# Neighbour-list masked attention followed by a top-two mixture-of-experts layer

A Trainium2 kernel in Tile, and a series of changes to it. Each change is traced through the code, then its result is given.

The kernel takes 4096 tokens of width 512 as 32 tiles of 128, normalises them, projects q, k and v to DRAM and lists each tile's neighbour keys; there are eight experts, so `w1` has 8 * 4 = 32 slices. The attention loop then takes one entry of `items` per step: GpSimd gathers `kv` and `mask` rows nine items ahead, TensorE scores and accumulates, ScalarE takes the exponential, and VectorE masks. A finished tile passes through `piece` for k from 1 to 6, and each group of tiles passes through routing jobs, one per step without a k of 1, 3 or 5; their scatters wait in `waiting` and write token rows to `xs_d`. Inside `tc.manual_schedule()` each queue takes the printed order, and the Trainium skill's page "TensorE: Matmul & The Clock Gate" states that the VectorE and GpSimd queues are strict FIFO; semaphores and slots order the engines against each other. A flag in `redo` sends all tokens through a dense recomputation, and the last phase runs the experts over blocks of `xs_d`.

## The inputs

The reference program's inputs, by name, type and shape:

~~~text
x: float32 [4096, 512]
adj: float32 [4096, 4096]
L0_gnn_Wks: float32 [8, 512, 64]
L0_gnn_Wqs: float32 [8, 512, 64]
L0_gnn_Wvs: float32 [8, 512, 64]
L0_gnn_Wo: float32 [8, 64, 512]
L0_ffn_Wg: float32 [512, 8]
L0_ffn_bg: float32 [8]
L0_ffn_W1: float32 [8, 512, 512]
L0_ffn_b1: float32 [8, 512]
L0_ffn_W2: float32 [8, 512, 512]
L0_ffn_b2: float32 [8, 512]
~~~

## The kernel

This version passes the check below. Parts that the changes do not touch are left out, as marked.

~~~python
import math
from contextlib import ExitStack
import concourse.bass as bass
import concourse.tile as tile
from concourse import mybir
from concourse.bass import ts
from concourse.masks import make_identity
from concourse._compat import with_exitstack
F32 = mybir.dt.float32
BF16 = mybir.dt.bfloat16
I32 = mybir.dt.int32
AF = mybir.ActivationFunctionType
ALU = mybir.AluOpType
AX = mybir.AxisListType
PSUM = bass.MemoryType.PSUM
DRAM = bass.MemoryType.DRAM
P = 128
EPS = 1e-5
IDENTITY_BIAS = 0.01
MASK_VAL = 1e16
LISTED = [
    28, 20, 18, 16, 15, 14, 13, 13, 12, 12, 11, 11, 11, 10, 10, 10,
    10, 10, 9, 9, 9, 9, 9, 9, 9, 8, 8, 8, 8, 8, 8, 8,
]
@with_exitstack
def kernel_body(
# ... lines 27 to 36 left out
    bg: bass.AP,
    W1: bass.AP,
    b1: bass.AP,
    W2: bass.AP,
    b2: bass.AP,
    out: bass.AP,
):
    nc = tc.nc
    N, D = x.shape
    H, KD = Wo.shape[0], Wo.shape[1]
    E, _, HID = W1.shape
    DC = D // P
    HC = HID // P
    NT = N // P
    TB = 512
    NTB = N // TB
    TPB = TB // P
    NP = H * KD // P
    KV = 2 * H * KD
    SP, PE = mybir.EngineType.SP, mybir.EngineType.PE
    DIAG = math.exp(IDENTITY_BIAS)
    LOW, HIGH = 1e-25, 1e37
    R = N + P
    NB = (2 * N + E * (P - 1)) // P
    W = D + 4
    listed = [min(n, NT) for n in LISTED]
    at = [sum(listed[:i]) for i in range(NT + 1)]
    const = ctx.enter_context(tc.tile_pool(name="const", bufs=1))
    dram = ctx.enter_context(tc.tile_pool(name="dram", bufs=1, space=DRAM))
    qT_d = dram.tile([P, NP, N], F32, name="qT_d")
    kT_d = dram.tile([P, NP, N], F32, name="kT_d")
    kv_d = dram.tile([N + 1, KV], F32, name="kv_d")
    xs_d = dram.tile([E * R + P, W], F32, name="xs_d")
    adjT_rows = adjT.rearrange("i k q -> (i k) q")
    ident = const.tile([P, P], F32, name="ident")
    make_identity(nc, ident)
    ones = const.tile([P, P], BF16, name="ones")
    nc.vector.memset(ones, 1.0)
    below = const.tile([P, P], BF16, name="below")
# ... lines 76 to 79 left out
    number = const.tile([P, 1], F32, name="number")
    nc.gpsimd.iota(number, pattern=[[0, 1]], base=0, channel_multiplier=1,
                   allow_small_or_imprecise_dtypes=True)
    key_of = const.tile([P, at[NT]], I32, name="key_of")
    mask_of = const.tile([P, at[NT]], I32, name="mask_of")
    longer = const.tile([P, NT], F32, name="longer")
    fine = const.tile([P, NT, 2], F32, name="fine")
    wo = const.tile([P, NP, D], F32, name="wo")
    Q4 = P // 4
    wg = const.tile([P, DC, Q4], F32, name="wg")
    nc.vector.memset(wg, 0.0)
    bg_sb = const.tile([P, E], F32, name="bg_sb")
    gather4 = const.tile([P, E], F32, name="gather4")
# ... lines 93 to 95 left out
    start_e = const.tile([P, E], F32, name="start_e")
    nc.gpsimd.iota(start_e, pattern=[[R, E]], base=0, channel_multiplier=0,
                   allow_small_or_imprecise_dtypes=True)
    before = const.tile([P, E, E], F32, name="before")
    nc.vector.memset(before, 0.0)
    for e in range(1, E):
        nc.vector.memset(before[:, e, :e], 1.0)
    kth = const.tile([P, 2, E], F32, name="kth")
    nc.vector.memset(kth[:, 0], 0.0)
    nc.vector.memset(kth[:, 1], 1.0)
    ids = const.tile([P, NT], F32, name="ids")
    nc.gpsimd.iota(ids, pattern=[[P, NT]], base=0, channel_multiplier=1,
                   allow_small_or_imprecise_dtypes=True)
    count = const.tile([P, E], BF16, name="count")
    nc.vector.memset(count, 0.0)
    nth = const.tile([P, NB], F32, name="nth")
    nc.gpsimd.iota(nth, pattern=[[1, NB]], base=0, channel_multiplier=0,
                   allow_small_or_imprecise_dtypes=True)
    full = const.tile([P, NT], F32, name="full")
    nc.gpsimd.iota(full, pattern=[[P, NT]], base=0, channel_multiplier=0,
                   allow_small_or_imprecise_dtypes=True)
    first = const.tile([P, NB], F32, name="first")
    table = const.tile([1, 2 * NB + E], I32, name="table")
    redo = const.tile([1, 1], I32, name="redo")
    def mean_var(pool, mv, xin, name):
        stats = pool.tile([P, nc.vector.BN_STATS_DIM], F32, tag="stats", name=f"stats_{name}")
        nc.vector.bn_stats(stats, xin)
        nc.vector.bn_aggr(mv[:, :2], stats)
    def inverse_root(mv):
        m, v, r, t = (mv[:, :, j] for j in range(4))
        nc.vector.tensor_scalar_add(v, v, EPS)
        nc.vector.tensor_scalar(
            r.bitcast(I32), v.bitcast(I32), -0.5, float(0x5F3759DF), op0=ALU.mult, op1=ALU.add
        )
        for _ in range(3):
            nc.vector.scalar_tensor_tensor(t, r, -0.5, r, op0=ALU.mult, op1=ALU.mult)
            nc.vector.tensor_mul(t, t, v)
            nc.vector.scalar_tensor_tensor(r, t, 1.5, r, op0=ALU.add, op1=ALU.mult)
        nc.vector.scalar_tensor_tensor(t, m, -1.0, r, op0=ALU.mult, op1=ALU.mult)
    def normalize(dst, xin, mv):
        nc.scalar.activation(dst, xin, AF.Identity, bias=mv[:, 3:4], scale=mv[:, 2:3])
    def transposed(psum, dst, src, name, tag="pt"):
        pt = psum.tile([P, DC, P], F32, tag=tag, name=f"pt_{name}")
        for c in range(DC):
            nc.tensor.transpose(pt[:, c, :], src[:, ts(c, P)], ident)
        nc.scalar.copy(dst, pt)
    C = N // P
    G = 4
    NX = C + 3
    CHUNK = 14
    with tc.tile_pool(name="adjT", bufs=3) as ap, tc.tile_pool(
        name="wqkv", bufs=1
    ) as wp, tc.tile_pool(name="p1", bufs=3) as work, tc.tile_pool(
        name="p1b", bufs=2
    ) as block, tc.tile_pool(name="lists", bufs=2) as lp, tc.tile_pool(
        name="ps1t", bufs=2, space=PSUM
    ) as ps_t, tc.tile_pool(name="ps1", bufs=3, space=PSUM) as ps, tc.tile_pool(
        name="ps1a", bufs=1, space=PSUM
    ) as ps_a, tc.tile_pool(
        name="ps1l", bufs=2, space=PSUM
    ) as ps_l, tc.manual_schedule():
        w = {n: wp.tile([P, DC, H * KD], F32, name=f"w{n}") for n in "kvq"}
        xts = {}
        def load_x(i):
            xts[i] = work.tile([P, D], F32, tag="xt", bufs=6, name=f"xt_{i}")
            nc.sync.dma_start(out=xts[i], in_=x[ts(i, P), :])
# ... lines 162 to 171 left out
        one_f = lp.tile([P, NT], F32, bufs=1, name="one_f")
        nc.vector.memset(one_f, 1.0)
        step = lp.tile([P, P], BF16, bufs=1, name="step")
# ... lines 175 to 178 left out
        other = lp.tile([P, NT], F32, bufs=1, name="other")
        part = lp.tile([P, NT], F32, bufs=1, name="part")
# ... lines 181 to 188 left out
        slots = lp.tile([P, max(listed) * P], F32, bufs=1, name="slots")
        nc.gpsimd.iota(slots, pattern=[[1, max(listed) * P]], base=0, channel_multiplier=0,
                       allow_small_or_imprecise_dtypes=True)
        slot_of = lp.tile([P, NT], F32, bufs=1, name="slot_of")
        nc.gpsimd.iota(slot_of, pattern=[[P, NT]], base=P, channel_multiplier=1,
                       allow_small_or_imprecise_dtypes=True)
        room = lp.tile([P, NT], F32, bufs=1, name="room")
        for i in range(NT):
            nc.gpsimd.memset(room[:, i : i + 1], float(listed[i] * P))
        again_c = lp.tile([P, G, C], F32, bufs=1, name="again_c")
        zero = lp.tile([1, KV], F32, bufs=1, name="zero")
        def list_constants():
            nc.vector.tensor_sub(step, ident, step)
            nc.vector.tensor_mul(other, other, part)
            nc.vector.tensor_scalar(other, other, -1.0, 1.0, op0=ALU.mult, op1=ALU.add)
            nc.vector.memset(again_c, 1.0)
            nc.vector.memset(again_c[:, :, 0:1], 0.0)
            nc.vector.memset(zero, 0.0)
            nc.sync.dma_start(out=kv_d[N : N + 1, :], in_=zero)
        adj_in, flags, base, row_x, started, rows_of = {}, {}, {}, {}, {}, {}
        def load_adj(i):
            adj_in[i] = ap.tile([P, C, P], F32, tag="a", name=f"adjT_{i}")
            nc.sync.dma_start(out=adj_in[i], in_=adjT[i, :N].rearrange("(p c) q -> p c q", c=C))
        def neighbours(i):
            g, j = divmod(i, G)
            if j == 0:
                flags[g] = lp.tile([P, G, C], F32, tag="flags", name=f"flags_{g}")
            nc.vector.tensor_reduce(flags[g][:, j, :], adj_in.pop(i), axis=AX.X, op=ALU.max)
        def count_1(g):
# ... lines 218 to 221 left out
            upto = lp.tile([P, G, C], F32, tag="upto", name=f"upto_{g}")
# ... lines 223 to 226 left out
            x_g = lp.tile([P, G, NX], BF16, tag="x", name=f"x_{g}")
            nc.vector.tensor_copy(x_g[:, :, :C], upto)
            row_x[g] = x_g
        def count_2(g):
            x_g = row_x[g]
            pb = ps_a.tile([P, 2, G], F32, tag="a", name=f"pb_{g}")
            nc.tensor.matmul(pb[:, 0], below, x_g[:, :, C - 1], start=True, stop=True)
            nc.tensor.matmul(pb[:, 1], ones, x_g[:, :, C - 1], start=True, stop=True)
            base[g] = pb
        def count_3(g):
            x_g, pb = row_x[g], base[g]
            b = lp.tile([P, G], F32, tag="base", name=f"base_{g}")
            nc.vector.tensor_copy(b, pb[:, 0])
            nc.vector.tensor_tensor(longer[:, ts(g, G)], pb[:, 1], room[:, ts(g, G)], op=ALU.is_gt)
            most = lp.tile([P, G, NT], F32, tag="most", name=f"most_{g}")
# ... lines 242 to 245 left out
            hi = lp.tile([P, G], F32, tag="hi", name=f"hi_{g}")
            nc.vector.tensor_reduce(hi, most, axis=AX.X, op=ALU.add)
            lo = lp.tile([P, G], F32, tag="lo", name=f"lo_{g}")
# ... lines 249 to 253 left out
        def steps(g):
            pd = ps_a.tile([P, G, NX], F32, tag="a", name=f"pd_{g}")
            nc.tensor.matmul(pd, step, row_x[g], start=True, stop=True)
            x_g = lp.tile([P, G, NX], BF16, tag="dx", name=f"dx_{g}")
            nc.scalar.copy(x_g, pd)
            row_x[g] = x_g
        def begun(i):
            g, j = divmod(i, G)
            n = listed[i] * P
            started[i] = lp.tile([P, n], BF16, tag="started", name=f"started_{i}")
            nc.gpsimd.tensor_scalar(
                started[i], slots[:, :n], base[g][:, j : j + 1], None, op0=ALU.is_ge
            )
        def chunks(i):
            return [(t0, min(CHUNK, listed[i] - t0)) for t0 in range(0, listed[i], CHUNK)]
        def list_rows(i, k):
            g, j = divmod(i, G)
            t0, m = chunks(i)[k]
            pr = ps_l.tile([P, CHUNK, NX], F32, tag="l", name=f"pr_{i}_{t0}")
            for t in range(m):
                nc.tensor.matmul(
                    pr[:, t, :], started[i][:, ts(t0 + t, P)], row_x[g][:, j, :],
                    start=True, stop=True,
                )
            rows_of[i, k] = pr
        def list_keys(i, k):
            t0, m = chunks(i)[k]
            pr = rows_of.pop((i, k))
            within = lp.tile([P, m], F32, tag="within", name=f"within_{i}_{t0}")
# ... lines 283 to 287 left out
            past = lp.tile([P, m, C], F32, tag="past", name=f"past_{i}_{t0}")
# ... lines 289 to 292 left out
            key = lp.tile([P, m], F32, tag="key", name=f"key_{i}_{t0}")
# ... lines 294 to 301 left out
        def tokens_1(i):
            b, t = divmod(i, TPB)
            if t == 0:
                mvs[b] = block.tile([P, TPB, 4], F32, tag="mv", name=f"mv_{b}")
            mean_var(work, mvs[b][:, t], xts[i], f"a{i}")
            if b == 0 and t == 0:
                inverse_root(mvs[b][:, :1])
            elif t == TPB - 1:
                inverse_root(mvs[b][:, int(b == 0) :])
        def tokens_2(i):
            b, t = divmod(i, TPB)
            xns[i] = work.tile([P, D], F32, tag="xn", name=f"xn_{i}")
            normalize(xns[i], xts.pop(i), mvs[b][:, t])
        def tokens_3(i):
            b, t = divmod(i, TPB)
            if t == 0:
                xTs[b] = block.tile([P, DC, TB], F32, tag="xT", name=f"xT_{b}")
            transposed(ps_t, xTs[b][:, :, ts(t, P)], xns.pop(i), f"a{i}")
        def lists_at(g, s):
            def rows(i):
                for k in range(len(chunks(i))):
                    list_rows(i, k)
                    if k:
                        list_keys(i, k - 1)
            def keys(i):
                list_keys(i, len(chunks(i)) - 1)
# ... lines 328 to 353 left out
        def project_kv(b, t):
            i = b * TPB + t
            row = work.tile([P, 2, H * KD], F32, tag="kv", name=f"kv_{i}")
            for s, n in enumerate("kv"):
                pv = ps.tile([P, H * KD], F32, tag="mm", name=f"p{n}_{i}")
                for c in range(DC):
                    nc.tensor.matmul(
                        pv, xTs[b][:, c, ts(t, P)], w[n][:, c, :],
                        start=(c == 0), stop=(c == DC - 1),
                    )
                nc.scalar.copy(row[:, s], pv)
            nc.sync.dma_start(out=kv_d[ts(i, P), :], in_=row.rearrange("p s d -> p (s d)"))
        def project_q(b, p, qT):
            pq = ps.tile([P, TB], F32, tag="mm", name=f"pq_{b}_{p}")
            for c in range(DC):
                nc.tensor.matmul(
                    pq, w["q"][:, c, ts(p, P)], xTs[b][:, c, :],
                    start=(c == 0), stop=(c == DC - 1),
                )
            nc.scalar.mul(qT[:, p, :], pq, KD ** -0.5)
# ... lines 374 to 386 left out
        for u in range(8 * NTB + 1):
# ... lines 388 to 395 left out
            if b < NTB:
# ... lines 397 to 405 left out
                else:
                    if s == 4:
                        qT = block.tile([P, NP, TB], F32, tag="qT", name=f"qT_{b}")
# ... lines 409 to 415 left out
            for f in due:
                f()
    def gate_0(pt, row):
        for c in range(DC):
            nc.tensor.transpose(pt[:, c, :], row[:, ts(c, P)], ident)
    def gate_1(i, xT, psum, tag):
        pg = psum.tile([P, P], F32, tag=tag, name=f"pg_{i}")
        for c in range(DC):
            nc.tensor.matmul(
                pg[c * Q4 : (c + 1) * Q4], wg[:, c, :], xT[:, c, :], start=True, stop=True,
                tile_position=(0, c * Q4),
            )
        return pg
    def gate_2(i, pg, pool):
        l4 = pool.tile([P, P], F32, tag="l4", name=f"l4_{i}")
        nc.scalar.copy(l4, pg)
        return l4
    def gate_3(i, l4, psum, tag):
        pl = psum.tile([P, E], F32, tag=tag, name=f"pl_{i}")
        nc.tensor.matmul(pl, l4, gather4, start=True, stop=True)
        return pl
    def route_1(m, l, pool, name):
        own = l.unsqueeze(3).to_broadcast([P, m, E, E])
        other = l.unsqueeze(2).to_broadcast([P, m, E, E])
        ahead = pool.tile([P, m, E, E], F32, tag="ahead", name=f"ahead_{name}")
        nc.vector.tensor_tensor(ahead, other, own, op=ALU.is_gt)
        same = pool.tile([P, m, E, E], F32, tag="same", name=f"same_{name}")
# ... lines 443 to 445 left out
        rank = pool.tile([P, m, E], F32, tag="rank", name=f"rank_{name}")
        nc.vector.tensor_reduce(rank, ahead, axis=AX.X, op=ALU.add)
        chosen = pool.tile([P, m, E], BF16, tag="chosen", name=f"chosen_{name}")
        nc.vector.tensor_single_scalar(chosen, rank, 2.0, op=ALU.is_lt)
        counts = pool.tile([P, m, E], BF16, tag="counts", name=f"counts_{name}")
        nc.vector.tensor_copy(counts, count.unsqueeze(1).to_broadcast([P, m, E]))
        if m > 1:
            more = pool.tile([P, E], F32, tag="chosen_m", name=f"chosen_m_{name}")
# ... lines 454 to 460 left out
    def route_2(m, chosen, counts, psum, tag, name):
        pp = psum.tile([P, m, E], F32, tag=tag, name=f"pp_{name}")
        nc.tensor.matmul(pp, below, chosen, start=True, stop=False)
        for j in range(m - 1):
            nc.tensor.matmul(
                pp[:, j + 1 :], ones,
                chosen[:, j].unsqueeze(1).to_broadcast([P, m - 1 - j, E]),
                start=False, stop=False,
            )
        nc.tensor.matmul(pp, ones, counts, start=False, stop=True)
        return pp
    def route_3(m, l, rank, pp, rows, pool, name):
        place = pool.tile([P, m, E], F32, tag="place", name=f"place_{name}")
        nc.vector.tensor_add(place, pp, start_e.unsqueeze(1).to_broadcast([P, m, E]))
        is_k = pool.tile([P, m, 2, E], F32, tag="is_k", name=f"is_k_{name}")
        nc.vector.tensor_tensor(
            is_k, rank.unsqueeze(2).to_broadcast([P, m, 2, E]),
            kth.unsqueeze(1).to_broadcast([P, m, 2, E]), op=ALU.is_equal,
        )
        part = pool.tile([P, m, 2, E], F32, tag="part", name=f"part_{name}")
        top = pool.tile([P, m, 2], F32, tag="top", name=f"top_{name}")
        nc.vector.tensor_mul(part, is_k, l.unsqueeze(2).to_broadcast([P, m, 2, E]))
        nc.vector.tensor_reduce(top, part, axis=AX.X, op=ALU.add)
        slot = pool.tile([P, m, 2], F32, tag="slot", name=f"slot_{name}")
        nc.vector.tensor_mul(is_k, is_k, place.unsqueeze(2).to_broadcast([P, m, 2, E]))
        nc.vector.tensor_reduce(slot, is_k, axis=AX.X, op=ALU.add)
        slot_i = pool.tile([P, m, 2], I32, tag="slot_i", name=f"slot_i_{name}")
        nc.vector.tensor_copy(slot_i, slot)
        less = pool.tile([P, m], F32, tag="less", name=f"less_{name}")
        nc.vector.tensor_sub(less, top[:, :, 1], top[:, :, 0])
        nc.scalar.activation(less, less, AF.Exp)
        more = pool.tile([P, m], F32, tag="more", name=f"more_{name}")
        nc.vector.tensor_scalar_add(more, less, 1.0)
        nc.vector.reciprocal(more, more)
        nc.vector.tensor_mul(rows[:, :, D + 1], less, more)
        nc.vector.tensor_sub(rows[:, :, D + 2], more, rows[:, :, D + 1])
        nc.vector.tensor_copy(rows[:, :, D + 3], slot[:, :, 0])
        return slot_i
    scatters = []
    def route_4(rows, slot_i, j, k, at_once=False):
        s = nc.gpsimd.indirect_dma_start(
            out=xs_d, out_offset=bass.IndirectOffsetOnAxis(ap=slot_i[:, j, k : k + 1], axis=0),
            in_=rows[:, j, :], in_offset=None,
        )
        for t in scatters[: len(scatters) - at_once]:
            tc.declare_no_dep(s.ins, t.ins, reason="other rows")
        scatters.append(s)
    why = "computed from counts that sum to 2 N"
    def finish_routing(pool, psum, blank):
        pn = psum.tile([P, E], F32, name="pn")
        nc.tensor.matmul(pn, ones, count, start=True, stop=True)
        many = pool.tile([P, E], F32, name="many")
        nc.vector.tensor_copy(many, pn)
        more = pool.tile([P, E, NT], F32, name="more")
# ... lines 515 to 518 left out
        tiles_e = pool.tile([P, E], F32, name="tiles_e")
        nc.vector.tensor_reduce(tiles_e, more, axis=AX.X, op=ALU.add)
        none = pool.tile([P, E], F32, name="none")
        nc.vector.memset(none, 0.0)
        upto = pool.tile([P, E], F32, name="upto_e")
# ... lines 524 to 526 left out
        past = pool.tile([P, NB, E], F32, name="past_e")
# ... lines 528 to 531 left out
        expert = pool.tile([P, NB], F32, name="expert")
# ... lines 533 to 546 left out
        nc.vector.tensor_add(first, first, number.to_broadcast([P, NB]))
        nc.sync.dma_start(out=xs_d[E * R : E * R + P, :], in_=blank)
        for e in range(E):
            last = nc.values_load(
                table[:, 2 * NB + e : 2 * NB + e + 1], engines=(SP,), min_val=e * R,
                max_val=e * R + N, skip_runtime_bounds_check_because=why,
            )
            s = nc.sync.dma_start(out=xs_d[bass.ds(last, P), :], in_=blank)
            for t in scatters:
                tc.declare_no_dep(s.ins, t.ins, reason="other rows")
            scatters.append(s)
    w1_cm = tc.tile_pool(name="w1", bufs=1)
    w1p = w1_cm.__enter__()
    w1 = w1p.tile([P, E, DC, HID], F32, name="w1")
    blank = w1p.tile([P, W], F32, name="blank")
    nc.vector.memset(blank, 0.0)
    nc.gpsimd.iota(blank[:, D : D + 1].bitcast(I32), pattern=[[0, 1]], base=N,
                   channel_multiplier=1)
    nc.sync.dma_start(out=out[N : N + P, :], in_=blank[:, :D])
    AHEAD = 9
    GROUPS = [4] * (NT // 4 - 1) + [2, 1, 1]
    with tc.tile_pool(name="kv", bufs=AHEAD + 1) as kvp, tc.tile_pool(
        name="p2", bufs=4
    ) as work, tc.tile_pool(name="p2a", bufs=2) as two, tc.tile_pool(
        name="p2o", bufs=1
    ) as single, tc.tile_pool(name="p3", bufs=2) as small, tc.tile_pool(
        name="ps_s", bufs=3, space=PSUM
    ) as ps_s, tc.tile_pool(name="ps_o", bufs=1, space=PSUM) as ps_o, tc.tile_pool(
        name="ps_k", bufs=1, space=PSUM
    ) as ps_k, tc.tile_pool(name="ps_e", bufs=2, space=PSUM) as ps_e:
        order = tc.manual_schedule()
        order.__enter__()
        ones32 = single.tile([P, Q4], F32, name="ones32")
        nc.vector.memset(ones32, 1.0)
        eye_d = single.tile([P, P], F32, name="eye_d")
        nc.vector.tensor_scalar_mul(eye_d, ident, DIAG)
        half_q = single.tile([P, 2, Q4], F32, name="half_q")
        nc.vector.memset(half_q, 0.0)
        spread = single.tile([P, NP, P], F32, name="spread")
# ... lines 586 to 588 left out
        for p in range(NP):
            u, j = divmod(p, 2)
            for r in range(2):
                row = (2 * u + r) * Q4 + j * Q4 // 2
                nc.vector.tensor_copy(
                    spread[:, p, r * KD : (r + 1) * KD],
                    ident[:, row : row + 1].to_broadcast([P, KD]),
                )
        q_in, x_in, kv, mask, kT, es, po, acc = {}, {}, {}, {}, {}, {}, {}, {}
        items = [(i, c) for i in range(NT) for c in range(-1, listed[i])]
        group_of, groups = {}, []
        for m in GROUPS:
            i0 = sum(GROUPS[: len(groups)])
            groups.append((i0, m))
            for i in range(i0, i0 + m):
                group_of[i] = len(groups) - 1
        def load_q(i):
            q_in[i] = two.tile([P, NP, P], F32, tag="q", name=f"q_{i}")
            nc.sync.dma_start(out=q_in[i], in_=qT_d[:, :, ts(i, P)])
        def load_x(i):
            x_in[i] = two.tile([P, D], F32, tag="xt", name=f"xr_{i}")
            nc.sync.dma_start(out=x_in[i], in_=x[ts(i, P), :])
        def fetch(n):
            i, c = items[n]
            kv[n] = kvp.tile([P, KV], F32, tag="kv", name=f"kv_{i}_{c}")
            mask[n] = kvp.tile([P, P], F32, tag="mask", name=f"mask_{i}_{c}")
            if c < 0:
                nc.sync.dma_start(out=kv[n], in_=kv_d[ts(i, P), :])
                nc.sync.dma_start(out=mask[n], in_=adjT[i, ts(i, P), :])
                return
            s = slice(at[i] + c, at[i] + c + 1)
            for to, src, of in ((kv[n], kv_d, key_of), (mask[n], adjT_rows, mask_of)):
                nc.gpsimd.indirect_dma_start(
                    out=to, out_offset=None, in_=src,
                    in_offset=bass.IndirectOffsetOnAxis(ap=of[:, s], axis=0),
                )
            if waiting and n % 3 == 0:
                waiting.pop(0)[1]()
        waiting = []
        def turn(n):
            kT[n] = work.tile([P, NP, P], F32, tag="kT", bufs=3, name=f"kT_{n}")
            pk = ps_k.tile([P, 2, TB], F32, tag="k", name=f"pk_{n}")
            for p in range(NP):
                for r in range(2):
                    half = slice(r * KD, (r + 1) * KD)
                    nc.tensor.transpose(
                        pk[:, r, ts(p, KD)], kv[n][half, ts(p, P)], ident[half, half]
                    )
            nc.scalar.copy(
                kT[n].rearrange("k p (r j) -> k r p j", r=2),
                pk[:, :, : NP * KD].rearrange("k r (p j) -> k r p j", p=NP),
            )
        def scores(n):
            i, c = items[n]
            s = [ps_s.tile([P, NP, P], F32, tag="s", name=f"s{r}_{i}_{c}") for r in range(2)]
            k = kT.pop(n)
            for p in range(NP):
                for r in range(2):
                    rows = slice(r * KD, (r + 1) * KD)
                    nc.tensor.matmul(
                        s[r][:, p, :], k[rows, p, :], q_in[i][rows, p, :],
                        start=True, stop=True,
                    )
            if c < 0:
                e = two.tile([P, 2 * NP, P], F32, tag="acc", name=f"acc_{i}")
                acc[i] = e
            else:
                e = work.tile([P, 2 * NP, P], F32, tag="e", name=f"e_{i}_{c}")
            for r in range(2):
                nc.scalar.activation(e[:, r * NP : (r + 1) * NP], s[r], AF.Exp)
            es[n] = e
        def masked(n):
            e, m = es[n], mask.pop(n)
            if items[n][1] < 0:
                nc.vector.tensor_max(m, m, eye_d)
            nc.vector.tensor_mul(e, e, m.unsqueeze(1).to_broadcast([P, 2 * NP, P]))
        def values(n):
            i, c = items[n]
            e = es.pop(n)
            if c < 0:
                po[i] = ps_o.tile([P, NP, P], F32, tag="o", name=f"po_{i}")
            v = kv.pop(n)[:, H * KD :]
            for p in range(NP):
                for r in range(2):
                    h = 2 * p + r
                    nc.tensor.matmul(
                        po[i][r * KD : (r + 1) * KD, p, :], v[:, ts(h, KD)], e[:, r * NP + p, :],
                        start=(c < 0 and p == 0), stop=(c == listed[i] - 1),
                        skip_group_check=True,
                    )
            if c >= 0:
                nc.vector.tensor_add(acc[i], acc[i], e)
        osb, sums, rinv, rb, py, mv, row, lg, x2T, l4 = ({} for _ in range(10))
        ranks, slots_i = {}, {}
        LAST = 6
        jobs = []
        first_of_step = []
        def piece(i, k):
# ... lines 687 to 689 left out
            if k == 1:
                sums[i] = ps_e.tile([P, P], F32, tag="e", name=f"sums_{i}")
                a = acc.pop(i)
                for t in range(2):
                    for q in range(4):
                        u, r = divmod(q, 2)
                        nc.tensor.matmul(
                            sums[i][q * Q4 : (q + 1) * Q4], half_q[:, t],
                            a[:, r * NP + 2 * u + t, :], start=(t == 0), stop=(t == 1),
                            tile_position=(0, q * Q4), skip_group_check=True,
                        )
            if k == 2:
                rinv[i] = single.tile([P, P], F32, tag="rinv", name=f"rinv_{i}")
                nc.vector.reciprocal(rinv[i], sums[i])
                test = single.tile([P, P], F32, tag="test", name=f"test_{i}")
                nc.scalar.activation(test, sums.pop(i), AF.Copy, accum_out=fine[:, i, 0:1])
                load_x(i)
            if k == 3:
                rb[i] = ps_e.tile([P, NP, P], F32, tag="e", name=f"rb_{i}")
                for p in range(NP):
                    nc.tensor.matmul(rb[i][:, p], spread[:, p], rinv[i], start=True, stop=True)
                test = single.tile([P, P], F32, tag="test", name=f"test2_{i}")
                nc.scalar.activation(test, rinv.pop(i), AF.Copy, accum_out=fine[:, i, 1:2])
            if k == 4:
                nc.vector.tensor_mul(osb[i], osb[i], rb.pop(i))
            if k == 5:
                py[i] = ps_e.tile([P, D], F32, tag="e", name=f"py_{i}")
                o = osb.pop(i)
                for p in range(NP):
                    nc.tensor.matmul(
                        py[i], o[:, p, :], wo[:, p, :], start=(p == 0), stop=(p == NP - 1)
                    )
            if k == 6:
                if j == 0:
                    while waiting and waiting[0][0] < g - 1:
                        waiting.pop(0)[1](True)
                    row[g] = small.tile([P, m, W], F32, tag="rows", name=f"rows_{g}")
                    lg[g] = small.tile([P, m, E], F32, tag="l", name=f"l_{g}")
                    mv[g] = small.tile([P, m, 4], F32, tag="mv", name=f"mv_{g}")
                    nc.vector.tensor_copy(
                        row[g][:, :, D].bitcast(I32), ids[:, i0 : i0 + m]
                    )
                y = row[g][:, j, :D] if m > 1 else x_in[i]
                nc.vector.tensor_add(y, x_in[i], py.pop(i))
                nc.sync.dma_start(out=out[ts(i, P), :], in_=y)
                mean_var(small, mv[g][:, j], y, f"b{i}")
                if j == m - 1:
                    jobs.extend(route(g))
                if m > 1:
                    x_in.pop(i)
        def route(g):
            i0, m = groups[g]
            def norm(j):
                y = row[g][:, j, :D]
                normalize(y, y if m > 1 else x_in.pop(i0), mv[g][:, j])
            def start():
                inverse_root(mv[g])
                return lambda: norm(0)
            def turn_x(j):
                pt = ps_e.tile([P, DC, P], F32, tag="e", name=f"pt_b{i0 + j}")
                gate_0(pt, row[g][:, j, :D])
                def then():
                    x2T[j] = single.tile([P, DC, P], F32, tag="x2T", name=f"x2T_{i0 + j}")
                    nc.scalar.copy(x2T[j], pt)
                return then
            def product(j):
                pg = gate_1(i0 + j, x2T.pop(j), ps_e, "e")
                def then():
                    l4[j] = gate_2(i0 + j, pg, single)
                return then
            def logits(j):
                pl = gate_3(i0 + j, l4.pop(j), ps_e, "e")
                def then():
                    nc.vector.tensor_add(lg[g][:, j], pl, bg_sb)
                    if j + 1 < m:
                        norm(j + 1)
                return then
            def rank():
                ranks[g] = route_1(m, lg[g], small, f"{g}")
            def place():
                r, chosen, counts = ranks.pop(g)
                pp = route_2(m, chosen, counts, ps_e, "e", f"{g}")
                def then():
                    slots_i[g] = route_3(m, lg.pop(g), r, pp, row[g], small, f"{g}")
                    for t in range(m):
                        for s in range(2):
                            waiting.append((g, lambda at_once=False, t=t, s=s: route_4(
                                row[g], slots_i[g], t, s, at_once)))
                return then
            todo = [start]
            for j in range(m):
                todo += [lambda j=j: turn_x(j), lambda j=j: product(j), lambda j=j: logits(j)]
            return todo + [rank, place]
        left = []
        def begin():
            while first_of_step:
                first_of_step.pop(0)()
        def later(n):
            busy = False
            for n0, i in left:
                piece(i, n - n0)
                busy = busy or n - n0 in (1, 3, 5)
            if jobs and not busy:
                then = jobs.pop(0)()
                if then:
                    first_of_step.append(then)
        load_q(0)
        for n in range(AHEAD):
# ... lines 798 to 803 left out
        loads = [(e, c) for e in range(E) for c in range(DC)]
        for n, (i, c) in enumerate(items):
            begin()
            if n + AHEAD < len(items):
                fetch(n + AHEAD)
            if c == 2 and i + 1 < NT:
                load_q(i + 1)
            if n >= 56 and n % 7 == 0 and loads:
                e, d = loads.pop(0)
                nc.sync.dma_start(out=w1[:, e, d], in_=W1[e, ts(d, P), :])
            if c < 0 and i:
                osb[i - 1] = single.tile([P, NP, P], F32, tag="o", bufs=2, name=f"o_{i - 1}")
                nc.scalar.copy(osb[i - 1], po.pop(i - 1))
            if n + 3 < len(items):
                turn(n + 3)
            if n + 2 < len(items):
                scores(n + 2)
            values(n)
            later(n)
            if n + 2 < len(items):
                masked(n + 2)
            if c == listed[i] - 1:
                left.append((n, i))
        order.__exit__(None, None, None)
        osb[NT - 1] = single.tile([P, NP, P], F32, tag="o", bufs=2, name=f"o_{NT - 1}")
        nc.scalar.copy(osb[NT - 1], po.pop(NT - 1))
        n = len(items)
        while n <= len(items) + LAST or jobs or first_of_step:
            begin()
            later(n)
            while waiting:
                waiting.pop(0)[1]()
            n += 1
        bad = small.tile([P, NT, 3], F32, name="bad")
# ... lines 838 to 840 left out
        least = small.tile([P, 1], F32, name="least")
        nc.vector.tensor_reduce(least, bad, axis=AX.XY, op=ALU.min)
        nc.vector.tensor_single_scalar(least, least, 0.5, op=ALU.is_lt)
        pf = ps_e.tile([P, 1], F32, tag="e", name="pf")
        nc.tensor.matmul(pf[:1], least, ones32[:, :1], start=True, stop=True)
        nc.vector.tensor_copy(redo, pf[:1])
    w2_cm = tc.tile_pool(name="w2", bufs=1)
    w2p = w2_cm.__enter__()
    w2 = w2p.tile([P, E, HC, D], F32, name="w2")
    for e in range(E):
        nc.scalar.dma_start(out=w2[:, e], in_=W2[e].rearrange("(c p) f -> p c f", p=P))
    with tc.tile_pool(name="end", bufs=1) as pool, tc.tile_pool(
# ... lines 853 to 858 left out
    with tc.If(again > 0):
        with tc.tile_pool(name="g0", bufs=1) as one, tc.tile_pool(
            name="g0t", bufs=1, space=PSUM
        ) as ps_t, tc.For_i(0, N, P) as t0:
            k = one.tile([P, D], F32, name="gkr")
            nc.sync.dma_start(out=k, in_=kv_d[bass.ds(t0, P), : H * KD])
            kt = one.tile([P, NP, P], F32, name="gkT")
            transposed(ps_t, kt, k, "gk")
            nc.sync.dma_start(out=kT_d[:, :, bass.ds(t0, P)], in_=kt)
        v_d = kv_d[:N, H * KD :].rearrange("(c p) d -> p c d", p=P)
        with tc.tile_pool(name="g1", bufs=1) as one, tc.tile_pool(
            name="g2", bufs=2
        ) as work, tc.tile_pool(name="gs", bufs=2, space=PSUM) as ps_s, tc.tile_pool(
            name="gt", bufs=2, space=PSUM
        ) as ps_t, tc.tile_pool(name="go", bufs=1, space=PSUM) as ps_o, tc.tile_pool(
            name="ge", bufs=1, space=PSUM
        ) as ps_e, tc.For_i(0, N, P) as t0:
            q = one.tile([P, NP, P], F32, name="gq")
            nc.sync.dma_start(out=q, in_=qT_d[:, :, bass.ds(t0, P)])
            xt = one.tile([P, D], F32, name="gx")
            nc.sync.dma_start(out=xt, in_=x[bass.ds(t0, P), :])
            po = ps_o.tile([P, H, KD], F32, name="gpo")
            rinv = one.tile([P, H], F32, name="grinv")
            for h in range(H):
                pr, r0 = divmod(h * KD, P)
                s = one.tile([P, N], F32, tag="gs", name=f"gs_{h}")
                nc.sync.dma_start(out=s, in_=adj[bass.ds(t0, P), :])
                d = s[:, bass.ds(t0, P)]
                nc.vector.tensor_max(d, d, ident)
# ... lines 888 to 892 left out
                for j in range(N // TB):
                    k = work.tile([P, TB], F32, tag="gk", name=f"gk_{h}_{j}")
                    nc.sync.dma_start(out=k, in_=kT_d[:, pr, ts(j, TB)])
                    pss = ps_s.tile([P, TB], F32, tag="s", name=f"gps_{h}_{j}")
                    nc.tensor.matmul(
                        pss, q[r0 : r0 + KD, pr, :], k[r0 : r0 + KD, :],
                        start=True, stop=True,
                    )
                    new = work.tile([P, 1], F32, tag=f"top{j}", name=f"gtop_{h}_{j}")
                    nc.vector.tensor_tensor_reduce(
                        out=s[:, ts(j, TB)], in0=pss, in1=s[:, ts(j, TB)], scale=1.0,
                        scalar=-3.0e38 if top is None else top,
                        op0=ALU.add, op1=ALU.max, accum_out=new,
                    )
                    top = new
                neg = work.tile([P, 1], F32, tag="neg", name=f"gneg_{h}")
                nc.vector.tensor_scalar_mul(neg, top, -1.0)
                total = work.tile([P, 1], F32, tag="total", name=f"gtotal_{h}")
                nc.scalar.activation(s, s, AF.Exp, bias=neg, accum_out=total)
                nc.vector.reciprocal(rinv[:, h : h + 1], total)
                for g in range(NT // TPB):
                    vh = work.tile([P, TPB, KD], F32, tag="gv", name=f"gv_{h}_{g}")
                    nc.sync.dma_start(out=vh, in_=v_d[:, ts(g, TPB), ts(h, KD)])
                    pt = ps_t.tile([P, TPB, P], F32, tag="t", name=f"gpt_{h}_{g}")
                    for j in range(TPB):
                        nc.tensor.transpose(pt[:, j, :], s[:, ts(g * TPB + j, P)], ident)
                    sT = work.tile([P, TPB, P], F32, tag="sT", name=f"gsT_{h}_{g}")
                    nc.vector.tensor_copy(sT, pt)
# ... lines 921 to 926 left out
            o = one.tile([P, H, KD], F32, name="go")
            nc.vector.tensor_mul(o, po, rinv.unsqueeze(2).to_broadcast([P, H, KD]))
            oT = one.tile([P, NP, P], F32, name="goT")
            transposed(ps_e, oT, o.rearrange("p h k -> p (h k)"), "go")
            py = ps_e.tile([P, D], F32, tag="y", name="gpy")
# ... lines 932 to 939 left out
        with tc.tile_pool(name="g3", bufs=1) as one, tc.tile_pool(
            name="g3p", bufs=1, space=PSUM
        ) as psum:
            now = one.tile([P, 1], F32, name="gnow")
            nc.vector.tensor_copy(now, number)
            with tc.For_i(0, N, P) as t0:
                xt = one.tile([P, D], F32, name="gx2")
                nc.sync.dma_start(out=xt, in_=out[bass.ds(t0, P), :])
                rows = one.tile([P, 1, W], F32, name="grows")
                nc.vector.tensor_copy(rows[:, :, D].bitcast(I32), now)
                nc.vector.tensor_scalar_add(now, now, float(P))
                m = one.tile([P, 1, 4], F32, name="gmv")
# ... lines 952 to 954 left out
                xT = one.tile([P, DC, P], F32, name="gx2T")
                transposed(psum, xT, rows[:, 0, :D], "g", "a")
                lg4 = gate_2("g", gate_1("g", xT, psum, "b"), one)
                l = one.tile([P, 1, E], F32, name="gl")
# ... lines 959 to 966 left out
        with tc.tile_pool(name="g4", bufs=1) as pool, tc.tile_pool(
# ... lines 968 to 970 left out
    with tc.tile_pool(name="p4", bufs=2) as work, tc.tile_pool(
        name="ps_x", bufs=2, space=PSUM
    ) as ps_x, tc.tile_pool(name="ps_h", bufs=2, space=PSUM) as ps_h, tc.tile_pool(
        name="ps_t", bufs=2, space=PSUM
    ) as ps_t, tc.tile_pool(name="ps_y", bufs=2, space=PSUM) as ps_y:
        rows, es, xTs, bs, hs, hTs = {}, {}, {}, {}, {}, {}
        def fetch(b):
            e = nc.values_load(
                table[:, b : b + 1], engines=(SP, PE), min_val=0, max_val=E - 1,
                skip_runtime_bounds_check_because=why,
            )
            f = nc.values_load(
                table[:, NB + b : NB + b + 1], engines=(SP,), min_val=0, max_val=E * R,
                skip_runtime_bounds_check_because=why,
            )
            r = work.tile([P, W], F32, tag="row", bufs=5, name=f"r_{b}")
            nc.sync.dma_start(out=r, in_=xs_d[bass.ds(f, P), :])
            bb = work.tile([P, 2, D], F32, tag="bb", bufs=4, name=f"bb_{b}")
            nc.sync.dma_start(out=bb[:, 0], in_=b1[bass.ds(e, 1), :].partition_broadcast(P))
            nc.sync.dma_start(out=bb[:, 1], in_=b2[bass.ds(e, 1), :].partition_broadcast(P))
            rows[b], es[b], bs[b] = r, e, bb
        def turn(b):
            xT = work.tile([P, DC, P], F32, tag="xT", name=f"xT4_{b}")
            transposed(ps_x, xT, rows[b], f"e{b}")
            xTs[b] = xT
        def hidden(b):
            ph = ps_h.tile([P, HID], F32, tag="h", name=f"ph_{b}")
            for c in range(DC):
                nc.tensor.matmul(
                    ph, xTs[b][:, c, :], w1[:, bass.ds(es[b], 1), c, :],
                    start=(c == 0), stop=(c == DC - 1),
                )
            h = work.tile([P, HID], F32, tag="h", name=f"h_{b}")
            nc.vector.tensor_add(h, ph, bs[b][:, 0])
            nc.scalar.activation(h, h, AF.Gelu)
            hs[b] = h
        def turn_hidden(b):
            pt = ps_t.tile([P, HC, P], F32, tag="t", name=f"pht_{b}")
            for c in range(HC):
                nc.tensor.transpose(pt[:, c, :], hs[b][:, ts(c, P)], ident)
            hT = work.tile([P, HC, P], F32, tag="hT", name=f"hT_{b}")
            nc.vector.tensor_copy(hT, pt)
            hTs[b] = hT
        def second(b):
            r = rows[b]
            gate = work.tile([P, 2], F32, tag="gate", name=f"gate_{b}")
# ... lines 1017 to 1023 left out
            py = ps_y.tile([P, D], F32, tag="y", name=f"py_{b}")
# ... lines 1025 to 1029 left out
            y = work.tile([P, D], F32, tag="y", bufs=3, name=f"y_{b}")
# ... lines 1031 to 1055 left out
_INS = [
# ... lines 1057 to 1059 left out
SPARE = 128
_OUTS = [((4096 + SPARE, 512), "float32")]
def kernel(**inputs):
# ... lines 1063 to 1074 left out
    for name in _INS:
        a = _np.ascontiguousarray(inputs[name])
        arrays[f"in_{name}_dram"] = a
        args.append(
            nc.dram_tensor(
# ... lines 1080 to 1082 left out
    for i, (shape, dtype) in enumerate(_OUTS):
        dt = _mybir.dt.from_np(_np.dtype(dtype))
        args.append(nc.dram_tensor(f"out_{i}_dram", shape, dt, kind="ExternalOutput").ap())
# ... lines 1086 to 1090 left out
~~~

## The check

Each version is built for the chip and then run in the instruction-level simulator with its race detector on. The run must end, and the outputs must be finite and agree with the reference within bounds. A version can fail by a data race (a PSUM bank conflict among them), a semaphore race, a deadlock, NaN or inf, wrong values, a read of memory that it has not written, or a refusal by the build. The simulator fills memory that was never written with NaN and refuses most reads of bytes that still belong to an earlier tile. Tile gives a tile its slot at its first write; tiles of one tag take their slots in the order in which the code first writes them, while other ready work may be reordered; a deadlock over slots is found when the kernel is built.

## Change 1, to the kernel above

~~~diff
--- before.py
+++ after.py
@@ -18,10 +18,7 @@
 EPS = 1e-5
 IDENTITY_BIAS = 0.01
 MASK_VAL = 1e16
-LISTED = [
-    28, 20, 18, 16, 15, 14, 13, 13, 12, 12, 11, 11, 11, 10, 10, 10,
-    10, 10, 9, 9, 9, 9, 9, 9, 9, 8, 8, 8, 8, 8, 8, 8,
-]
+LISTED = [8]*32
 @with_exitstack
 def kernel_body(
     ctx: ExitStack,
@@ -502,7 +499,7 @@
             out=xs_d, out_offset=bass.IndirectOffsetOnAxis(ap=slot_i[:, j, k : k + 1], axis=0),
             in_=rows[:, j, :], in_offset=None,
         )
-        for t in scatters[: len(scatters) - at_once]:
+        for t in scatters:
             tc.declare_no_dep(s.ins, t.ins, reason="other rows")
         scatters.append(s)
     why = "computed from counts that sum to 2 N"
@@ -722,7 +719,7 @@
             if k == 6:
                 if j == 0:
                     while waiting and waiting[0][0] < g - 1:
-                        waiting.pop(0)[1](True)
+                        waiting.pop(0)[1]()
                     row[g] = small.tile([P, m, W], F32, tag="rows", name=f"rows_{g}")
                     lg[g] = small.tile([P, m, E], F32, tag="l", name=f"l_{g}")
                     mv[g] = small.tile([P, m, 4], F32, tag="mv", name=f"mv_{g}")
@@ -773,8 +770,7 @@
                     slots_i[g] = route_3(m, lg.pop(g), r, pp, row[g], small, f"{g}")
                     for t in range(m):
                         for s in range(2):
-                            waiting.append((g, lambda at_once=False, t=t, s=s: route_4(
-                                row[g], slots_i[g], t, s, at_once)))
+                            waiting.append((g, lambda t=t, s=s: route_4(row[g], slots_i[g], t, s)))
                 return then
             todo = [start]
             for j in range(m):
@@ -808,7 +804,7 @@
                 fetch(n + AHEAD)
             if c == 2 and i + 1 < NT:
                 load_q(i + 1)
-            if n >= 56 and n % 7 == 0 and loads:
+            if n >= 60 and n % 8 == 0 and loads:
                 e, d = loads.pop(0)
                 nc.sync.dma_start(out=w1[:, e, d], in_=W1[e, ts(d, P), :])
             if c < 0 and i:
~~~

The change sets every entry of `LISTED` to 8, drops the `at_once` argument so that each scatter is declared independent of all earlier ones, and issues the `w1` loads at every eighth item from 60. Two things are to be checked: whether `loads` is empty when the loop over the shortened `items` ends, and whether the scatters drained in `piece` write rows of `xs_d` that no other scatter writes.

`items` now holds nine entries for each of 32 tiles, 288 in all, so `n` ends at 287. `if n >= 60 and n % 8 == 0 and loads:` can hold at 64, 72, up to 280, which is 28 steps. `loads` starts with E * DC = 8 * 4 = 32 entries in expert order, one popped per step. The 28 pops fill `w1[:, 0]` to `w1[:, 6]`, and the four slices of expert 7 are still in the list when the loop ends.

Each queued lambda carries its own `t=t, s=s` and is popped once. `start_e` sets the experts R = 4224 rows apart, and `route_2` adds the `ones` product of each earlier tile of the group, so drained scatters write rows of their own.

The first place decides. `hidden` multiplies by `w1[:, bass.ds(es[b], 1), c, :]`, and `es[b]` comes from `table`. The `w1` pool is opened after the projection pools have closed and takes over their space. A block of expert 7 therefore reads bytes that still belong to an earlier tile; a chip would multiply by stale data.

Verdict: it reads memory that it has not written, or goes out of bounds.

Result: the version read memory that it had not written, or went out of bounds.

~~~text
RuntimeError: Attempt to read data for sbuf tensor w1_2391 (id: 416) accessed memory that's potentially conflicting with
  - wv_143 (line 154, id: 29)
~~~

## Change 2, to the kernel above

~~~diff
--- before.py
+++ after.py
@@ -497,12 +497,12 @@
         nc.vector.tensor_copy(rows[:, :, D + 3], slot[:, :, 0])
         return slot_i
     scatters = []
-    def route_4(rows, slot_i, j, k, at_once=False):
+    def route_4(rows, slot_i, j, k):
         s = nc.gpsimd.indirect_dma_start(
             out=xs_d, out_offset=bass.IndirectOffsetOnAxis(ap=slot_i[:, j, k : k + 1], axis=0),
             in_=rows[:, j, :], in_offset=None,
         )
-        for t in scatters[: len(scatters) - at_once]:
+        for t in scatters:
             tc.declare_no_dep(s.ins, t.ins, reason="other rows")
         scatters.append(s)
     why = "computed from counts that sum to 2 N"
@@ -773,8 +773,7 @@
                     slots_i[g] = route_3(m, lg.pop(g), r, pp, row[g], small, f"{g}")
                     for t in range(m):
                         for s in range(2):
-                            waiting.append((g, lambda at_once=False, t=t, s=s: route_4(
-                                row[g], slots_i[g], t, s, at_once)))
+                            waiting.append((g, lambda t=t, s=s: route_4(row[g], slots_i[g], t, s)))
                 return then
             todo = [start]
             for j in range(m):
@@ -808,7 +807,7 @@
                 fetch(n + AHEAD)
             if c == 2 and i + 1 < NT:
                 load_q(i + 1)
-            if n >= 56 and n % 7 == 0 and loads:
+            if n >= 60 and n % 8 == 0 and loads:
                 e, d = loads.pop(0)
                 nc.sync.dma_start(out=w1[:, e, d], in_=W1[e, ts(d, P), :])
             if c < 0 and i:
~~~

The change removes `at_once` from `route_4` and from the queued lambdas, declares each scatter independent of all earlier ones, and issues the `w1` loads at every eighth item from 60. Two things are to be checked: whether each call of a lambda in `waiting` reaches `route_4` with the `t` and `s` bound at its append, and whether `loads` is empty when the loop over `items` ends.

The queued lambda is now `lambda t=t, s=s:`, with `t` as its first parameter. The pops in `fetch` and after the loop pass nothing, so bound values hold there. The drain still reads `waiting.pop(0)[1](True)`, which sets `t` to True, used as index 1. Tile 27 ends at item 358, so group 6's 15 jobs run from step 364 to 384 and its eight scatters are appended at 385. The last call, `fetch(394)`, pops none, as 394 % 3 is 1. All eight are drained at tile 30's `k == 6`, where `g` is 8.

`loads` holds: 64, 72, up to 392 gives 42 steps for 32 entries.

The drained scatters all send `rows[:, 1, :]`, with `s` alternating. The first and third both use `slot_i[:, 1, 0:1]` and write the same rows of `xs_d`, yet `tc.declare_no_dep` removes the wait between them. The Trainium skill's "DMA: Bandwidth & Descriptors" says one queue does not order two DMAs. The group's other rows stay unwritten, but they are read only in the expert phase, after this race.

Verdict: it fails with a data race.

Result: the version failed with a data race.

~~~text
RaceCondition: Single-core race (core 0)
WRITE(xs_d_63) without proper synchronization with prior op WRITE(xs_d_63) that updates DMASW6_49 to 1552, but this WRITE only waited on DMASW6_49 >= 1536. Both are SDMA packets (numbered per (queue, engine) ring, over the whole run, in the order their producers registered them): prior is packet #774 on SWDGE queue 0 (qPoolDynamic) engine 0; current is packet #776 on SWDGE queue 0 (qPoolDynamic) engine 0: same ring (engine 0), but no packet from #774 up to (not including) #776 carries DMB or WB, and a bit on the later packet itself orders nothing before it. Remedy: DMB or WB on the earlier pac [cut]
[cut]
~~~

## Change 3, to the kernel above

~~~diff
--- before.py
+++ after.py
@@ -497,12 +497,12 @@
         nc.vector.tensor_copy(rows[:, :, D + 3], slot[:, :, 0])
         return slot_i
     scatters = []
-    def route_4(rows, slot_i, j, k, at_once=False):
+    def route_4(rows, slot_i, j, k):
         s = nc.gpsimd.indirect_dma_start(
             out=xs_d, out_offset=bass.IndirectOffsetOnAxis(ap=slot_i[:, j, k : k + 1], axis=0),
             in_=rows[:, j, :], in_offset=None,
         )
-        for t in scatters[: len(scatters) - at_once]:
+        for t in scatters:
             tc.declare_no_dep(s.ins, t.ins, reason="other rows")
         scatters.append(s)
     why = "computed from counts that sum to 2 N"
@@ -722,7 +722,7 @@
             if k == 6:
                 if j == 0:
                     while waiting and waiting[0][0] < g - 1:
-                        waiting.pop(0)[1](True)
+                        waiting.pop(0)[1]()
                     row[g] = small.tile([P, m, W], F32, tag="rows", name=f"rows_{g}")
                     lg[g] = small.tile([P, m, E], F32, tag="l", name=f"l_{g}")
                     mv[g] = small.tile([P, m, 4], F32, tag="mv", name=f"mv_{g}")
@@ -773,8 +773,7 @@
                     slots_i[g] = route_3(m, lg.pop(g), r, pp, row[g], small, f"{g}")
                     for t in range(m):
                         for s in range(2):
-                            waiting.append((g, lambda at_once=False, t=t, s=s: route_4(
-                                row[g], slots_i[g], t, s, at_once)))
+                            waiting.append((g, lambda t=t, s=s: route_4(row[g], slots_i[g], t, s)))
                 return then
             todo = [start]
             for j in range(m):
@@ -808,7 +807,7 @@
                 fetch(n + AHEAD)
             if c == 2 and i + 1 < NT:
                 load_q(i + 1)
-            if n >= 56 and n % 7 == 0 and loads:
+            if n >= 60 and n % 8 == 0 and loads:
                 e, d = loads.pop(0)
                 nc.sync.dma_start(out=w1[:, e, d], in_=W1[e, ts(d, P), :])
             if c < 0 and i:
~~~

The change removes `at_once` from `route_4`, the queued lambdas and the drain in `piece`, so each scatter is declared independent of all earlier ones, and issues the `w1` loads at every eighth item from 60. Two things are to be checked: whether scatters issued back to back write disjoint rows of `xs_d`, and whether `loads` is empty when the loop over `items` ends.

In the kernel above, a pop in `fetch` leaves `at_once` False, and `scatters[: len(scatters) - at_once]` is then the whole list. Only drained scatters gain a declaration, each against its direct predecessor. The drain now reads `waiting.pop(0)[1]()`, so `t` and `s` keep their appended values; group 6's eight, all drained at tile 30, are eight different pairs. `start_e` sets the experts R = 4224 rows apart. `kth` compares `rank` with 0 and 1, and an expert has one rank per token, so a token's two scatters go to different experts. Within an expert, `pp` sums `below`, the `ones` product of each earlier tile's `chosen`, and `counts`, so tokens get different places. Back-to-back scatters touch disjoint rows, and no order between them is needed.

`items` has 363 listed entries and 32 with `c` of -1, 395 in all. The load condition can hold at 64, 72, up to 392, 42 steps. `loads` has 8 * 4 = 32 entries and the last is popped at 64 + 31 * 8 = 312, so `w1` is complete before `hidden` reads it.

Verdict: it passes the check.

Result: the version passed the check.

## Change 4, on top of change 3

~~~diff
--- before.py
+++ after.py
@@ -18,10 +18,7 @@
 EPS = 1e-5
 IDENTITY_BIAS = 0.01
 MASK_VAL = 1e16
-LISTED = [
-    28, 20, 18, 16, 15, 14, 13, 13, 12, 12, 11, 11, 11, 10, 10, 10,
-    10, 10, 9, 9, 9, 9, 9, 9, 9, 8, 8, 8, 8, 8, 8, 8,
-]
+LISTED = [8]*32
 @with_exitstack
 def kernel_body(
     ctx: ExitStack,
@@ -622,8 +619,8 @@
                     out=to, out_offset=None, in_=src,
                     in_offset=bass.IndirectOffsetOnAxis(ap=of[:, s], axis=0),
                 )
-            if waiting and n % 3 == 0:
-                waiting.pop(0)[1]()
+            if waiting and n % 4 == 0:
+                waiting.pop(0)()
         waiting = []
         def turn(n):
             kT[n] = work.tile([P, NP, P], F32, tag="kT", bufs=3, name=f"kT_{n}")
@@ -721,8 +718,6 @@
                     )
             if k == 6:
                 if j == 0:
-                    while waiting and waiting[0][0] < g - 1:
-                        waiting.pop(0)[1]()
                     row[g] = small.tile([P, m, W], F32, tag="rows", name=f"rows_{g}")
                     lg[g] = small.tile([P, m, E], F32, tag="l", name=f"l_{g}")
                     mv[g] = small.tile([P, m, 4], F32, tag="mv", name=f"mv_{g}")
@@ -773,7 +768,7 @@
                     slots_i[g] = route_3(m, lg.pop(g), r, pp, row[g], small, f"{g}")
                     for t in range(m):
                         for s in range(2):
-                            waiting.append((g, lambda t=t, s=s: route_4(row[g], slots_i[g], t, s)))
+                            waiting.append(lambda t=t, s=s: route_4(row[g], slots_i[g], t, s))
                 return then
             todo = [start]
             for j in range(m):
@@ -831,7 +826,7 @@
             begin()
             later(n)
             while waiting:
-                waiting.pop(0)[1]()
+                waiting.pop(0)()
             n += 1
         bad = small.tile([P, NT, 3], F32, name="bad")
         nc.vector.tensor_single_scalar(bad[:, :, 0], fine[:, :, 0], HIGH, op=ALU.is_lt)
~~~

The change sets every entry of `LISTED` to 8, pops a queued scatter at every fourth item instead of every third, and removes the drain in `piece`. Two things are to be checked: whether every `route_4` reading `row[g - 2]` is issued before `row[g]` is first written, and whether `loads` is empty when the loop over the shortened `items` ends.

Tile 3 now ends at item 35, so its `k == 6` at step 41 extends `jobs` by 15. `place` falls at step 61 and eight scatters are appended at 62. Tile 8 first writes `row[2]` at step 86. From `fetch(71)` on, pops come at 76, 80, 84, 88, 92, 96, 100 and 104, since 72 has `c < 0` and returns early. Step 86 has reached `fetch(95)`, which is five pops.

The two `rows` slots belong to groups 0 and 1, so the Vector copy into `row[2]` waits for group 0's last scatter. GpSimd goes on through `fetch(97)`, with the sixth pop at 96. `fetch(98)` needs a `kv` slot, and the ten hold items 88 to 97. Item 88 is freed by `values(88)`, which needs `masked(88)`, printed after `later(86)` and so behind the waiting copy. Two scatters remain behind `fetch(98)`, and the circle closes.

`loads` also fails: 64 to 280 gives 28 steps for 32 entries, leaving `w1[:, 7]` unwritten. The slot circle is found first, when the kernel is built.

Verdict: it deadlocks.

Result: the version deadlocked.

~~~text
DeadlockException: Deadlock detected!
Tile rows_2_6725 (needed by I-6728, InstTensorCopy from kernel.py::724) is waiting for a slot of tag 'rows' of pool 'p3' (bufs=2); all of that tag's slots are held by rows_0_3231, rows_1_4928.
Tile pt_b6_6783 (needed by I-6784, InstMatmult from kernel.py::417) is waiting for a slot of tag 'e' of pool 'ps_e' (bufs=2); all of that tag's slots are held by pl_5_6734, py_8_6678.
Tile kv_10_7_6842 (needed by I-6846, InstDMACopy from kernel.py::618) is waiting for a slot of tag 'kv' of pool 'kv' (bufs=10); all of that tag's slots are held by kv_10_-1_6429, kv_10_0_6478, kv_10_1_6533, kv_10_2_6585, kv_10_3_6637, kv_10_4_6684, kv_10_5_6739, kv_10_6_6791, kv_9_6_6329, kv_9_7_6382.
If the tiles on a line above must be live at the same time, raise bufs= for their tag or give some of them another tag.
[cut]
~~~

## Change 5, on top of change 3

~~~diff
--- before.py
+++ after.py
@@ -18,10 +18,7 @@
 EPS = 1e-5
 IDENTITY_BIAS = 0.01
 MASK_VAL = 1e16
-LISTED = [
-    28, 20, 18, 16, 15, 14, 13, 13, 12, 12, 11, 11, 11, 10, 10, 10,
-    10, 10, 9, 9, 9, 9, 9, 9, 9, 8, 8, 8, 8, 8, 8, 8,
-]
+LISTED = [8]*32
 @with_exitstack
 def kernel_body(
     ctx: ExitStack,
@@ -807,7 +804,7 @@
                 fetch(n + AHEAD)
             if c == 2 and i + 1 < NT:
                 load_q(i + 1)
-            if n >= 60 and n % 8 == 0 and loads:
+            if n >= 56 and n % 7 == 0 and loads:
                 e, d = loads.pop(0)
                 nc.sync.dma_start(out=w1[:, e, d], in_=W1[e, ts(d, P), :])
             if c < 0 and i:
~~~

The change sets every entry of `LISTED` to 8 and issues the `w1` loads at every seventh item from 56 instead of every eighth from 60. Two things are to be checked: whether `loads` is empty when the loop over the shortened `items` ends, and whether a tile with more neighbours than its `room` is marked in `longer` and recomputed under `tc.If(again > 0)`.

Thirty-two tiles of nine items make 288, so `n` ends at 287. `if n >= 56 and n % 7 == 0 and loads:` can hold at 56, 63, up to 287, which is 34 steps. `loads` has 8 * 4 = 32 entries, and the last is popped at 56 + 31 * 7 = 273. Every slice of `w1` is therefore issued before `hidden` reads one. Groups now follow each other faster, but the drain in `piece` still issues the scatters of group g - 2 before `row[g]` is written.

`room` is filled with `float(listed[i] * P)`, now 1024, and `count_3` sets `longer` where the total `pb[:, 1]` is greater. The lists shrink with it: `started[i]` is 1024 wide and `key_of` has 32 * 8 = 256 columns, so no index leaves its tile. `least` takes the minimum over `bad`, three entries per tile; `fine` has two columns per tile, which leaves the third entry for `longer`, though the lines that fill it are left out. Any value below 0.5 makes `pf`, and so `redo`, positive. Under `tc.If(again > 0)` each pass loads `adj[bass.ds(t0, P), :]`, all 4096 keys, with keys from `kT_d` and values from `v_d`. Routing then starts again from `out`. A cut list spoils only what this branch replaces.

Verdict: it passes the check.

Result: the version passed the check.

## Change 6, on top of change 3

~~~diff
--- before.py
+++ after.py
@@ -622,8 +622,8 @@
                     out=to, out_offset=None, in_=src,
                     in_offset=bass.IndirectOffsetOnAxis(ap=of[:, s], axis=0),
                 )
-            if waiting and n % 3 == 0:
-                waiting.pop(0)[1]()
+            if waiting and n % 4 == 0:
+                waiting.pop(0)()
         waiting = []
         def turn(n):
             kT[n] = work.tile([P, NP, P], F32, tag="kT", bufs=3, name=f"kT_{n}")
@@ -721,8 +721,6 @@
                     )
             if k == 6:
                 if j == 0:
-                    while waiting and waiting[0][0] < g - 1:
-                        waiting.pop(0)[1]()
                     row[g] = small.tile([P, m, W], F32, tag="rows", name=f"rows_{g}")
                     lg[g] = small.tile([P, m, E], F32, tag="l", name=f"l_{g}")
                     mv[g] = small.tile([P, m, 4], F32, tag="mv", name=f"mv_{g}")
@@ -773,7 +771,7 @@
                     slots_i[g] = route_3(m, lg.pop(g), r, pp, row[g], small, f"{g}")
                     for t in range(m):
                         for s in range(2):
-                            waiting.append((g, lambda t=t, s=s: route_4(row[g], slots_i[g], t, s)))
+                            waiting.append(lambda t=t, s=s: route_4(row[g], slots_i[g], t, s))
                 return then
             todo = [start]
             for j in range(m):
@@ -831,7 +829,7 @@
             begin()
             later(n)
             while waiting:
-                waiting.pop(0)[1]()
+                waiting.pop(0)()
             n += 1
         bad = small.tile([P, NT, 3], F32, name="bad")
         nc.vector.tensor_single_scalar(bad[:, :, 0], fine[:, :, 0], HIGH, op=ALU.is_lt)
~~~

The change queues scatters without their group number, pops one at every fourth item instead of every third, and removes the drain in `piece` ahead of `row[g]`. Two things are to be checked: whether every `route_4` reading `row[g - 2]` is issued before `row[g]` is first written, and whether each `slots_i` tile keeps its slot until the last queued scatter that reads it is issued.

Tile 19 ends at item 281, so group 4's 15 jobs run from step 287 to 307 and its eight scatters are appended at 308; group 3's last left at `fetch(308)`, step 299. `row[5]` at step 297 waits for that one, but `fetch(308)` reuses the `kv` slot of item 298, and `masked(298)` is printed at step 296, so that wait ends. Tile 24 ends at item 331 and first writes `row[6]` at step 337. From `fetch(317)` on, pops come at 320, 324, 328, 336, 340, 344, 348 and 352, since 332 has `c < 0` and returns early. Step 337 has reached `fetch(346)`, six pops.

`slots_i[6]` is first written in group 6's `place`, after `row[6]`, so the two `slot_i` slots still cover groups 4 and 5. That place holds.

Both `rows` slots belong to groups 4 and 5, so the Vector copy into `row[6]` waits. GpSimd goes on through `fetch(348)`, the seventh pop. `fetch(349)` needs a `kv` slot, and the ten hold items 339 to 348. Item 339 is freed by `values(339)`, which needs `masked(339)`, printed after `later(337)` and so behind the waiting copy. The eighth scatter sits behind `fetch(349)`, and the circle closes.

Verdict: it deadlocks.

Result: the version deadlocked.

~~~text
DeadlockException: Deadlock detected!
Tile rows_6_18629 (needed by I-18632, InstTensorCopy from kernel.py::727) is waiting for a slot of tag 'rows' of pool 'p3' (bufs=2); all of that tag's slots are held by rows_4_14651, rows_5_16659.
Tile kv_26_7_18745 (needed by I-18749, InstDMACopy from kernel.py::621) is waiting for a slot of tag 'kv' of pool 'kv' (bufs=10); all of that tag's slots are held by kv_25_6_18237, kv_25_7_18284, kv_26_-1_18336, kv_26_0_18385, kv_26_1_18440, kv_26_2_18489, kv_26_3_18541, kv_26_4_18588, kv_26_5_18646, kv_26_6_18695.
If the tiles on a line above must be live at the same time, raise bufs= for their tag or give some of them another tag.
  line 1083, in kernel: with _tile.TileContext(nc) as tc:
~~~
